# A change to a kernel

A Trainium2 kernel in raw Bass. Each change is traced through the code before it is run; then its result is given, and at the end why.

## The inputs

From the reference program:

~~~python
kernel_name = 'mk_dlrm_tower_d1_rec_r8_18cb6b'
~~~

The reference program's inputs, by name, type and shape:

~~~text
dense_ctx: float32 [2048, 16]
ids: int32 [2048, 32]
tbl_0: float32 [125000, 16]
tbl_1: float32 [12500, 16]
tbl_2: float32 [1000, 16]
tbl_3: float32 [1000, 16]
tbl_4: float32 [12500, 16]
tbl_5: float32 [1250, 16]
tbl_6: float32 [125000, 16]
tbl_7: float32 [12500, 16]
tbl_8: float32 [1000, 16]
tbl_9: float32 [1250, 16]
tbl_10: float32 [1250, 16]
tbl_11: float32 [1000, 16]
tbl_12: float32 [1250, 16]
tbl_13: float32 [1250, 16]
tbl_14: float32 [1250, 16]
tbl_15: float32 [125000, 16]
tbl_16: float32 [1000, 16]
tbl_17: float32 [125000, 16]
tbl_18: float32 [1250, 16]
tbl_19: float32 [12500, 16]
tbl_20: float32 [12500, 16]
tbl_21: float32 [1000, 16]
tbl_22: float32 [1000, 16]
tbl_23: float32 [12500, 16]
tbl_24: float32 [125000, 16]
tbl_25: float32 [12500, 16]
tbl_26: float32 [1250, 16]
tbl_27: float32 [1250, 16]
tbl_28: float32 [1000, 16]
tbl_29: float32 [125000, 16]
tbl_30: float32 [1000, 16]
tbl_31: float32 [12500, 16]
W_top1: float32 [208, 512]
b_top1: float32 [512]
W_top2: float32 [512, 256]
b_top2: float32 [256]
W_top3: float32 [256, 1]
L0_rec_W0: float32 [32, 32, 64]
L0_rec_W1: float32 [32, 64, 64]
L0_rec_W2: float32 [32, 64, 64]
~~~

## The kernel

This version passes the check below. Lines that stand in the diff are not repeated here, as marked.

~~~python
from contextlib import ExitStack
import concourse.bass as bass
import numpy as np
from concourse import mybir
FP32 = mybir.dt.float32
F32R = mybir.dt.float32r
I32 = mybir.dt.int32
U32 = mybir.dt.uint32
ACT = mybir.ActivationFunctionType
ALU = mybir.AluOpType
AX = mybir.AxisListType
B, M, D, K = 2048, 32, 16, 64
NB = 128
BT = B // NB
BLK = 512
PAIRS = B * D // (2 * BLK)
H1, H2 = 512, 256
ND = 16
SHIFT_TILES = 5
# ... lines 20 to 32 stand in the diff
ORDER = ([(1, t) for t in SEQUENCE[1][:LEAD]]
# ... lines 34 to 47 stand in the diff
    return not is_int(x) or low <= x <= high
class Step:
    def __init__(self, c, k):
        self.c, self.k = c, k
        self.s = UNROLL * c + (STEP0 + k)
# ... lines 53 to 62 stand in the diff
        return (STEP0 + self.k + d) % 2
    def tile_parity(self, d=0):
        return ((STEP0 + self.k + d) // 2) % 2
    def at(self, d):
        if is_int(self.s):
            return peeled(self.s + d) if 0 <= self.s + d <= LAST else None
        return Step(self.c, self.k + d)
    def has(self, layer):
        return within(self.s, 0, PAIRS - 1) if layer == 1 else within(self.s, 1, LAST)
    def unit(self, pos):
        d, pos = pos // SLOTS, pos % SLOTS
        step = self.at(d) if d else self
# ... lines 75 to 81 stand in the diff
        self.first = self.tile == SEQUENCE[self.layer][0]
        self.last = self.tile == SEQUENCE[self.layer][-1]
        s = step.s
        before = sum(step.has(layer) for layer, _ in ORDER[:pos])
# ... lines 86 to 92 stand in the diff
    for s in range(STEP0):
        one_step(None, peeled(s))
    with eng.Fori(0, LOOPS) as c:
        for k in range(UNROLL):
            one_step(c, Step(c, k))
# ... lines 98 to 104 stand in the diff
        def pb(name, shape):
            return ctx.enter_context(nc.psum_tensor(name, shape, FP32))
        def sem(name):
            return ctx.enter_context(nc.semaphore(name))
        ident = sb("ident", [128, 128])
        ident_r = sb("ident_r", [128, 128], F32R)
        rows = sb("rows", [128, NT // 2, 128], F32R)
        sums = sb("sums", [64, SHIFT_TILES, 128], F32R)
# ... lines 113 to 120 stand in the diff
        idx = [sb(f"idx{i}", [128, M], I32) for i in range(2)]
        emb = sb("emb", [128, M, D])
        parts = sb("parts", [128, D, 2, 2, M], F32R)
        x0 = [sb(f"x0_{i}", [128, D * NB], F32R) for i in range(2)]
        sq = [sb(f"sq{i}", [128, 2, BLK]) for i in range(2)]
        xk = {l: [sb(f"x{l}_{i}", [128, 2, BLK]) for i in range(2)] for l in (1, 2)}
        x3 = [sb(f"x3_{i}", [128, BLK]) for i in range(2)]
        prod = sb("prod", [128, PRODS, 2, BLK])
        kept = sb("kept", [128, SINGLE + 2 * DOUBLE, 2, BLK])
# ... lines 130 to 159 stand in the diff
        s_w12 = sem("w12_loaded")
        s_wtop = sem("wtop_loaded")
        s_gather = sem("gathered")
# ... lines 163 to 169 stand in the diff
        s_high = sem("high_ready")
        s_low = sem("low_ready")
        s_ev = sem("event_ready")
# ... lines 173 to 209 stand in the diff
            def load_ids(b, par):
                sp.dma_start(idx[par][:, :], ids[bass.ds(b * NB, NB), :]).then_inc(s_ids[par], 16)
            load_ids(0, 0)
# ... lines 213 to 229 stand in the diff
            sp.dma_start(bt2[:, :], b_top2.rearrange("(k p) -> p k", p=128),
                         allow_slow_non_contiguous=True).then_inc(s_wtop, 16)
            sp.wait_ge(s_gather, 16 * M)
            load_ids(2, 0)
            def tile_traffic(b, par, load):
                if load:
                    sp.wait_ge(s_gather, 16 * M * (b + 2))
                    load_ids(b + 3, 1 - par)
                sp.wait_ge(s_y, b + 1)
                sp.dma_start(out.rearrange("b one -> one b")[:, bass.ds(b * NB, NB)], y[:, bass.ds(b * NB, NB)])\
                    .then_inc(s_out, 16)
            with sp.Fori(0, BT - 4, 2) as b:
                tile_traffic(b, 0, True)
                tile_traffic(b + 1, 1, True)
            for b in range(BT - 4, BT):
                tile_traffic(b, b % 2, b + 3 < BT)
            sp.wait_ge(s_out, 16 * BT)
        @block.gpsimd
        def _(pool):
            def gather(b, par, nth, lo, hi):
                if lo == 0:
                    pool.wait_ge(s_ids[par], 16 * nth)
                    if not is_int(b) or b > 0:
                        pool.wait_ge(s_low, b)
                        pool.wait_ge(s_high, b)
                pool.sem_inc(s_go, 1)
                for m in range(lo, hi):
                    pool.indirect_dma_start(
                        emb[:, m, :], None, tables[m],
                        bass.IndirectOffsetOnAxis(ap=idx[par][:, m:m + 1].bitcast(U32), axis=0)
                    ).then_inc(s_gather, 16)
            def z_of_layer(l, pair, pp, tp, b):
                p = 64 * l
                a_half, b_half = xk[l][pp][0:p, 0, :], xk[l][pp][0:p, 1, :]
                pool.wait_ge(s_x[l], pair + 1)
                if pp == 0:
                    if not is_int(b) or b >= 2:
                        pool.wait_ge(s_half, 3 * (b - 1))
                    pool.tensor_tensor(z[l][tp], a_half, b_half, ALU.add).then_inc(s_z[l], 1)
                else:
                    pool.wait_ge(s_z[l], pair)
                    pool.tensor_tensor(z[l][tp], z[l][tp], a_half, ALU.add).then_inc(s_zm[l], 1)
                    pool.wait_ge(s_zm[l], b + 1)
                    pool.tensor_tensor(z[l][tp], z[l][tp], b_half, ALU.add).then_inc(s_z[l], 1)
            def z_reduce(b, tp):
                pool.wait_ge(s_x[3], 2 * b + 2)
                pool.tensor_tensor(x3[0][:, :], x3[0][:, :], x3[1][:, :], ALU.add).then_inc(s_z[3], 1)
                pool.wait_ge(s_z[1], 2 * b + 2)
                pool.wait_ge(s_z[2], 2 * b + 2)
                pool.wait_ge(s_z[3], b + 1)
                for l, zl in ((1, z[1][tp]), (2, z[2][tp]), (3, x3[0])):
                    pool.tensor_tensor(zh[l], zl[:, 0:2 * NB], zl[:, 2 * NB:4 * NB], ALU.add).then_inc(s_half, 1)
                pool.wait_ge(s_half, 3 * b + 3)
                pool.tensor_tensor(zr12[:, :], zh[2][:, 0:NB], zh[2][:, NB:2 * NB], ALU.add).then_inc(s_zr, 1)
                pool.tensor_tensor(zr3[:, :], zh[3][:, 0:NB], zh[3][:, NB:2 * NB], ALU.add).then_inc(s_zr, 1)
# ... lines 285 to 290 stand in the diff
            z_of_layer(1, 0, 0, 0, 0)
            def one_step(c, st):
                s, b = st.s, st.b
                if st.odd:
                    if within(b, 1, BT):
# ... lines 296 to 301 stand in the diff
                    if within(b, 2, BT):
                        pool.wait_ge(s_y, b - 1)
                if within(s, 0, PAIRS - 2):
                    z_of_layer(1, s + 1, st.pair_parity(1), st.tile_parity(1), b + st.odd)
                if within(s, 0, PAIRS - 1):
                    z_of_layer(2, s, st.pair_parity(0), st.tile_parity(), b)
# ... lines 308 to 335 stand in the diff
                    act.wait_ge(s_l0, SHIFT_TILES * (pair + 1))
                else:
                    last = (st if layer == 1 else st.at(-1)).unit(ORDER.index((layer, SEQUENCE[layer][-1])))
                    act.wait_ge(s_unit, last.index + 1)
                if nxt == 3:
                    if pp == 0 and not (is_int(pair) and pair < 2):
                        act.wait_ge(s_half, 3 * (st.b - 1))
                    nc.scalar.activation(x3[pp][:, :], acc[2][:, :], ACT.Relu).then_inc(s_x[3], 1)
                    return
                if not is_int(pair) or pair >= 2:
                    user = st.at(-1).unit(ORDER.index((nxt, SEQUENCE[nxt][-1])))
                    act.wait_ge(s_prod, user.index + 1)
                    act.wait_ge(s_z[nxt], pair - 1)
                for half in range(2):
                    for copy in range(2):
# ... lines 351 to 365 stand in the diff
                    nc.scalar.activation(h1[:, :, :], exch[:, :].rearrange("p (m b) -> p m b", b=NB),
                                         ACT.Relu).then_inc(s_taken, 1)
                elif n == 1:
                    for j in range(H2 // 128):
                        last = nc.scalar.activation(h2[:, j, :], exch[:, j * NB:(j + 1) * NB], ACT.Relu,
                                                    bias=bt2[:, j:j + 1])
                    last.then_inc(s_taken, 1)
                else:
                    nc.scalar.copy(y[:, bass.ds(b * NB, NB)], exch[0:1, 0:NB]).then_inc(s_taken, 1)
                    act.wait_ge(s_taken, e + 1)
# ... lines 376 to 447 stand in the diff
                                        emb[:, :, :].rearrange("p m d -> p d m").unsqueeze(2)
                                        .to_broadcast([128, D, 2, M]),
                                        parts[:, :, :, 0, :].bitcast(FP32), ALU.subtract).then_inc(s_low, 1)
            split_low(0)
            def products(q):
# ... lines 453 to 459 stand in the diff
                                        xk[q.layer][q.pp][:, :, :], ALU.mult).then_inc(s_prod, 1)
            def one_step(c, st):
                for slot in range(SLOTS):
                    if slot == SPLIT_LOW_SLOT and not st.odd and within(st.b, 0, BT - 2):
                        split_low(st.b + 1)
                    q = st.unit(slot)
                    if q:
                        products(q)
            run_steps(dve, one_step)
        @block.tensor
# ... lines 470 to 508 stand in the diff
                pe.wait_ge(s_prod, q.index + 1)
                if q.first and not (is_int(q.pair) and q.pair == 0):
                    pe.wait_ge(s_x[q.layer + 1], q.pair)
                for half in range(2):
                    last = mm(acc[q.layer][64 * half:64 * half + 64, :], wk[q.layer][:, q.tile, :],
                              prod[:, q.buf, half, :], start=q.first, stop=q.last)
                last.then_inc(s_unit, 1)
            def mlp1(e, chunks, b):
# ... lines 517 to 528 stand in the diff
                exchange(e)
                for j in range(H2 // 128):
                    for k in range(H1 // 128):
                        last = mm(exch[:, j * NB:(j + 1) * NB], wt2[:, k, j * 128:(j + 1) * 128], h1[:, k, :],
                                  start=k == 0, stop=k == H1 // 128 - 1)
                last.then_inc(s_ev, 1)
            def mlp3(e):
                exchange(e)
                for k in range(H2 // 128):
                    last = mm(exch[0:1, 0:NB], wt3[:, k:k + 1], h2[:, k, :], start=k == 0, stop=k == H2 // 128 - 1)
                last.then_inc(s_ev, 1)
            pe.wait_ge(s_const, 16 * 4)
            pe.wait_ge(s_ones, 1)
            for b in range(BT):
# ... lines 543 to 600 stand in the diff
            mlp3(e + 2)
def kernel(**inputs):
    import numpy as _np
    import concourse.bacc as _bacc
    from concourse import mybir as _mybir
    from concourse.bass_utils import run_bass_kernel_spmd as _run
    nc = _bacc.Bacc("TRN2", target_bir_lowering=False, num_devices=1)
    arrays = {}
    def dram(name, a):
        a = _np.ascontiguousarray(a)
        arrays[f"in_{name}"] = a
        return nc.dram_tensor(f"in_{name}", a.shape, _mybir.dt.from_np(a.dtype), kind="ExternalInput").ap()
    args = {n: dram(n, inputs[n]) for n in inputs}
    p = _np.arange(128)[:, None, None]
    j = _np.arange(NT // 2)[None, :, None]
    q = _np.arange(128)[None, None, :]
    sel_rows = (p % M == 4 * j + 2 * (p // 64) + q // 64).astype(_np.float32)
# ... lines 618 to 628 stand in the diff
~~~

## The check

Each version is built for the chip and then run in the instruction-level simulator with its race detector on. The run must end, and the outputs must be finite and agree with the reference within bounds. A version can fail by a data race, a semaphore race, a deadlock, NaN or inf, wrong values, a read of memory that it has not written, or a refusal by the build. The simulator fills memory that was never written with NaN and refuses most reads of bytes that still belong to an earlier tile.

## Change 1, to the kernel above

~~~diff
--- before.py
+++ after.py
@@ -20,13 +20,12 @@
 NT = M * K // 128
 DOUBLE = 6
 SINGLE = NT - DOUBLE
-BANKS = 4
-PRODS = 4
-BEHIND, AHEAD = 2, 2
+PRODS = 5
+BEHIND, AHEAD = 3, 2
 PREP = D * NB // BLK
-SQUARES = 2 * SHIFT_TILES
 MLP = 3
 STEP0, UNROLL, LOOPS = 3, 4, 6
+FOLD = 128 * (SHIFT_TILES - 1) + M
 LAST = PAIRS
 LEAD = 4
 SEQUENCE = {1: list(range(NT)), 2: list(range(DOUBLE, NT)) + list(range(DOUBLE))}
@@ -34,14 +33,20 @@
          + [x for a, b in zip(SEQUENCE[2][:NT - LEAD], SEQUENCE[1][LEAD:]) for x in ((2, a), (1, b))]
          + [(2, t) for t in SEQUENCE[2][NT - LEAD:]])
 SLOTS = len(ORDER)
-PREP_SLOT = {1 + e: e for e in range(PREP)}
-SQ_SLOT = {6 + 2 * n: (n // 2, n % 2) for n in range(SQUARES)}
-L0_SLOT = {10 + 4 * t: t for t in range(SHIFT_TILES)}
-MLP1_SLOT = {0: (0, 1), 1: (2, 3)}
-MLP2_SLOT, MLP3_SLOT = 3, 5
-X3_SLOT, X1_SLOT, X2_SLOT = 2, 27, 30
+ROWS_SLOT = {p - AHEAD: [p] for p, (layer, _) in enumerate(ORDER) if layer == 1}
+for p in (1, 3):
+    ROWS_SLOT[p - AHEAD - 1] += ROWS_SLOT.pop(p - AHEAD)
+ROWS_SLOT = {slot % SLOTS: [(-(slot // SLOTS), p) for p in ps] for slot, ps in ROWS_SLOT.items()}
+SQ_SLOT = {3 + 4 * t: t for t in range(SHIFT_TILES)}
+L0_SLOT = {7 + 4 * t: t for t in range(SHIFT_TILES)}
+SPLIT_HIGH_SLOT, SPLIT_LOW_SLOT = 17, 20
+PREP_SLOT = {28 + e: e for e in range(PREP)}
 DENSE_SLOT = 20
-SPLIT_HIGH_SLOT, SPLIT_LOW_SLOT = 22, 25
+MLP1_SLOT = {28: (0, 1), 29: (2, 3)}
+MLP2_SLOT, MLP3_SLOT = 31, 1
+X3_SLOT, X1_SLOT, X2_SLOT = 3, 24, 31
+USES = NT + SHIFT_TILES
+USES_BEFORE = SHIFT_TILES + len(ROWS_SLOT[SLOTS - AHEAD])
 def is_int(x):
     return isinstance(x, int)
 def within(x, low, high):
@@ -53,10 +58,34 @@
         self.b = 2 * c + (STEP0 + k) // 2
         self.odd = (STEP0 + k) % 2
         evens = self.b + self.odd
-        mlps = max(evens - 2, 0) if is_int(evens) else evens - 2
-        self.event = (self.b + 1) * (PREP + SQUARES) + evens * SQUARES + mlps * MLP
-        if is_int(self.s) and self.s == LAST:
-            self.event -= PREP + SQUARES
+        self.event = PREP * (evens + 1)
+        if is_int(self.s):
+            self.event = PREP * (min(evens, BT - 1) + 1)
+            self.event += 2 * max(self.b - 1, 0) + max(evens - 2, 0)
+        else:
+            self.event = self.event + (self.b - 1) * 2 + (evens - 2)
+        self.use = USES * self.s + USES_BEFORE
+        self.use_parity = (USES * (STEP0 + k) + USES_BEFORE) % 2
+    def uses(self, slot):
+        n, found = 0, []
+        for t in range(slot + 1):
+            found = []
+            for d, p in ROWS_SLOT.get(t, ()):
+                q = self.unit(p + d * SLOTS)
+                if q:
+                    found.append((q, None, self.use + n, (self.use_parity + n) % 2))
+                    n += 1
+            if t in SQ_SLOT and within(self.s, 0, PAIRS - 2):
+                found.append((None, SQ_SLOT[t], self.use + n, (self.use_parity + n) % 2))
+                n += 1
+        return found
+    def use_of(self, what):
+        if what in (0, 1):
+            return self.use + (what - 2)
+        for slot in range(SLOTS):
+            for q, t, index, _ in self.uses(slot):
+                if (q.pos == what and q.step is self) if q else what == -1 - t:
+                    return index
     def of_parity(self, d):
         return self.c + ((STEP0 + self.k) // 2 + d) // 2 + 1
     def pair_parity(self, d):
@@ -75,7 +104,7 @@
         return Unit(step, pos) if step and step.has(ORDER[pos][0]) else None
 class Unit:
     def __init__(self, step, pos):
-        self.step = step
+        self.step, self.pos = step, pos
         self.layer, self.tile = ORDER[pos]
         d = 0 if self.layer == 1 else -1
         self.pair, self.pp, self.tp = step.s + d, step.pair_parity(d), step.tile_parity(d)
@@ -86,7 +115,6 @@
         self.index = (0 if is_int(s) and s == 0 else 2 * NT * s - NT) + before
         self.buf = before % PRODS
         self.place = self.tile - DOUBLE if self.tile >= DOUBLE else SINGLE + DOUBLE * self.pp + self.tile
-        self.rows = NT * self.pair + self.tile
 def peeled(s):
     return Step((s - STEP0) // UNROLL, (s - STEP0) % UNROLL)
 def run_steps(eng, one_step):
@@ -98,7 +126,7 @@
     for s in range(STEP0 + UNROLL * LOOPS, LAST + 1):
         one_step(None, peeled(s))
 def tower(nc, dense, ids, tables, w_top1, b_top1, w_top2, b_top2, w_top3, w0, w1, w2,
-          sel_rows, sel_sums, identity, out):
+          sel_rows, sel_sums, sel_fold, identity, out):
     with ExitStack() as ctx:
         def sb(name, shape, dt=FP32):
             return ctx.enter_context(nc.sbuf_tensor(name, shape, dt))
@@ -113,8 +141,7 @@
         u = sb("u", [128, SHIFT_TILES, K])
         wk = {1: sb("w1s", [128, NT, K]), 2: sb("w2s", [128, NT, K])}
         wt_a = sb("wt_a", [128, H1])
-        wt_b = sb("wt_b", [128, H1])
-        wt_c = sb("wt_c", [ND + 1, H1])
+        wt_b = sb("wt_b", [K + ND + 1, H1])
         wt2 = sb("wt2", [128, H1 // 128, H2])
         wt3 = sb("wt3", [128, H2 // 128])
         bt2 = sb("bt2", [128, H2 // 128])
@@ -130,30 +157,28 @@
         mixed = sb("mixed", [128, B])
         dense_t = mixed[64:64 + ND + 1, :]
         y = mixed[96:97, :]
-        dense_now = sb("dense_now", [ND + 1, NB])
         z2 = sb("z2", [128, 2, BLK])
         z = {1: [mixed[0:64, i * BLK:(i + 1) * BLK] for i in range(2)], 2: [z2[:, i, :] for i in range(2)]}
         zh23 = sb("zh23", [128, 2, 2 * NB])
         zh = {1: mixed[0:64, 2 * BLK:2 * BLK + 2 * NB], 2: zh23[:, 0, :], 3: zh23[:, 1, :]}
-        zr12, zr3 = sb("zr12", [128, NB]), sb("zr3", [128, NB])
+        zr12, zr3, z3b = sb("zr12", [128, NB]), sb("zr3", [128, NB]), sb("z3b", [K, NB])
+        z3_dense = sb("z3_dense", [K + ND + 1, NB])
         h1 = sb("h1", [128, H1 // 128, NB])
         h2 = sb("h2", [128, H2 // 128, NB])
         def stage(place, p, shape):
             n = int(np.prod(shape))
-            flat = kept[0:p, place:place + 2, :, :].rearrange("p s h n -> p (s h n)")[:, 0:n]
+            flat = kept[0:p, place:place + -(-n // (2 * BLK)), :, :].rearrange("p s h n -> p (s h n)")[:, 0:n]
             return flat.rearrange("p (a b) -> p a b", b=shape[1])
         rows_raw = stage(0, 128, (NT // 2, 128))
         sums_raw = stage(1, 64, (SHIFT_TILES, 128))
-        w0_mh = stage(2, 128, (SHIFT_TILES, K))
-        w0_hm = stage(3, 128, (4, K))
-        w0_pair = stage(4, 128, (4, K))
-        w0_rows = stage(5, M, (M, K))
-        w0_cols = stage(7, M, (M, K))
-        dense_in = stage(9, 128, (BT, ND + 1))
-        w0_sum = sb("w0_sum", [M, 3, K])
+        w0_in = stage(2, 128, (M * M // 128, K))
+        dense_in = stage(3, 128, (BT, ND + 1))
+        fold = stage(4, 128, (M * M // 128, FOLD))
         wide = pb("wide", [128, 2, 2, BLK])
         acc = [pb(f"acc{l}", [128, BLK]) for l in range(3)]
         exch = pb("exch", [128, BLK])
+        first_banks = [exch, acc[1], acc[2], acc[0]]
+        WTOP_DMAS = 6
         s_ids = [sem(f"ids_loaded{i}") for i in range(2)]
         s_const = sem("consts_loaded")
         s_w0 = sem("w0_loaded")
@@ -163,7 +188,7 @@
         s_go = sem("gather_may_start")
         s_sel = sem("selectors_ready")
         s_ones = sem("ones_ready")
-        s_prep = sem("w0_steps")
+        s_fold = sem("w0_folded")
         s_u = sem("u_ready")
         s_dtr = sem("dense_transposed")
         s_dt = sem("dense_t_ready")
@@ -173,37 +198,19 @@
         s_taken = sem("event_taken")
         s_l0 = sem("l0_tile_done")
         s_wide = sem("wide_ready")
+        s_took = sem("wide_taken")
         s_prod = sem("prod_ready")
-        s_keep = sem("rows_kept")
         s_unit = sem("unit_done")
         s_x = {1: sem("x1_ready"), 2: sem("x2_ready"), 3: sem("x3_ready")}
         s_zm = {1: sem("z1_second"), 2: sem("z2_second")}
         s_z = {1: sem("z1_summed"), 2: sem("z2_summed"), 3: sem("z3_summed")}
         s_half = sem("z_halved")
         s_zr = sem("z_reduced")
-        s_dense = sem("dense_now_ready")
+        s_z3b = sem("z3_moved")
+        s_z3 = sem("z3_joined")
+        s_dense = sem("dense_picked")
         s_y = sem("y_ready")
         s_out = sem("out_stored")
-        def bank(e):
-            if not (is_int(e) and e < PREP + SQUARES):
-                return exch[:, :]
-            n = e % (BANKS + 1)
-            return wide[:, n // 2, n % 2, :] if n < BANKS else exch[:, :]
-        w0_flat = w0.rearrange("m h k -> (m h) k")
-        def w0_pieces():
-            for s in range(M // 2 + 1):
-                t, p = s // 4, 32 * (s % 4)
-                for lo, hi, wrap in ((0, M - s, 0), (M - s, M, M)):
-                    if hi == lo:
-                        continue
-                    first = lo * M + lo + s - wrap
-                    n = hi - lo
-                    yield (w0_mh[p + lo:p + hi, t, :], w0_flat[first:first + (M + 1) * (n - 1) + 1:M + 1, :])
-                    if 0 < s < M // 2:
-                        first = (lo + s - wrap) * M + lo
-                        yield (w0_hm[p + lo:p + hi, t, :],
-                               w0_flat[first:first + (M + 1) * (n - 1) + 1:M + 1, :])
-        W0_DMAS = len(list(w0_pieces())) + 2
         block = ctx.enter_context(nc.Block())
         @block.sync
         def _(sp):
@@ -213,17 +220,15 @@
             load_ids(1, 1)
             sp.dma_start(dense_in[:, :, 0:ND], dense.rearrange("(t p) f -> p t f", p=NB)).then_inc(s_const, 16)
             sp.dma_start(ident[:, :], identity).then_inc(s_const, 16)
+            sp.dma_start(sums_raw[:, :, :], sel_sums).then_inc(s_const, 16)
             sp.dma_start(rows_raw[:, :, :], sel_rows).then_inc(s_const, 16)
-            sp.dma_start(sums_raw[:, :, :], sel_sums).then_inc(s_const, 16)
             for l, w in ((1, w1), (2, w2)):
                 for mi in range(2):
                     sp.dma_start(wk[l][64 * mi:64 * mi + 64, :, :],
                                  w.rearrange("(i two) h k -> two h i k", two=2)[mi]).then_inc(s_w12, 16)
             sp.dma_start(wt_a[:, :], w_top1[0:2 * K, :]).then_inc(s_wtop, 16)
-            for h in range(2):
-                sp.dma_start(wt_b[64 * h:64 * h + 64, :], w_top1[2 * K:3 * K, :]).then_inc(s_wtop, 16)
-            sp.dma_start(wt_c[0:ND, :], w_top1[3 * K:3 * K + ND, :]).then_inc(s_wtop, 16)
-            sp.dma_start(wt_c[ND:ND + 1, :], b_top1.rearrange("(a n) -> a n", a=1)).then_inc(s_wtop, 16)
+            sp.dma_start(wt_b[0:K + ND, :], w_top1[2 * K:3 * K + ND, :]).then_inc(s_wtop, 16)
+            sp.dma_start(wt_b[K + ND:K + ND + 1, :], b_top1.rearrange("(a n) -> a n", a=1)).then_inc(s_wtop, 16)
             sp.dma_start(wt2[:, :, :], w_top2.rearrange("(k p) n -> p k n", p=128)).then_inc(s_wtop, 16)
             sp.dma_start(wt3[:, :], w_top3.rearrange("(k p) n -> p (k n)", p=128),
                          allow_slow_non_contiguous=True).then_inc(s_wtop, 16)
@@ -285,6 +290,9 @@
                 pool.wait_ge(s_zr, 3 * b + 2)
                 pool.tensor_tensor(zr12[0:64, :], zh[1][:, 0:NB], zh[1][:, NB:2 * NB], ALU.add).then_inc(s_zr, 1)
                 pool.wait_ge(s_zr, 3 * b + 3)
+            def join_z3(b):
+                pool.wait_ge(s_z3b, b + 1)
+                pool.tensor_tensor(z3_dense[0:K, :], zr3[0:K, :], z3b[:, :], ALU.add).then_inc(s_z3, 1)
             pool.memset(dense_in[:, :, ND:ND + 1], 1.0).then_inc(s_ones, 1)
             gather(0, 0, 1, 0, M)
             gather(1, 1, 1, 0, M // 2)
@@ -296,6 +304,8 @@
                         z_reduce(b - 1, st.tile_parity(-2))
                     if within(b, 0, BT - 3):
                         gather(b + 2, st.tile_parity(), st.of_parity(2), 0, M // 2)
+                    if within(b, 1, BT):
+                        join_z3(b - 1)
                 else:
                     if within(b, 0, BT - 2):
                         gather(b + 1, st.tile_parity(2), None, M // 2, M)
@@ -308,28 +318,28 @@
             run_steps(pool, one_step)
             pool.wait_ge(s_y, BT - 1)
             z_reduce(BT - 1, (BT - 1) % 2)
+            join_z3(BT - 1)
         @block.scalar
         def _(act):
-            for dst, src in w0_pieces():
-                act.dma_start(dst, src).then_inc(s_w0, 16)
-            act.dma_start(w0_rows[:, :, :], w0).then_inc(s_w0, 16)
-            act.dma_start(w0_cols[:, :, :], w0.rearrange("m h k -> h m k")).then_inc(s_w0, 16)
+            act.dma_start(w0_in[:, :, :], w0.rearrange("m h k -> (m h) k").rearrange("(a p) k -> p a k", p=128))\
+                .then_inc(s_w0, 16)
+            act.dma_start(fold[:, :, :], sel_fold).then_inc(s_w0, 16)
             def split_high(b):
                 act.wait_ge(s_gather, 16 * M * (b + 1))
                 nc.scalar.copy(parts[:, :, :, 0, :],
                                emb[:, :, :].rearrange("p m d -> p d m").unsqueeze(2)
                                .to_broadcast([128, D, 2, M])).then_inc(s_high, 1)
-            def prep_event(e, n, tp):
+            def prep_event(e, n, tp, bank):
                 act.wait_ge(s_ev, e + 1)
-                nc.scalar.copy(x0[tp][:, n * BLK:(n + 1) * BLK], bank(e)).then_inc(s_taken, 1)
-            def square_event(e, t, half, pair):
-                p = 128 if t < SHIFT_TILES - 1 else 32
+                nc.scalar.copy(x0[tp][:, n * BLK:(n + 1) * BLK], bank[:, :]).then_inc(s_taken, 1)
+            def square(index, buf, t, pair):
+                p = 128 if t < SHIFT_TILES - 1 else M
                 if t >= 2:
                     act.wait_ge(s_l0, SHIFT_TILES * pair + t - 1)
                 elif not is_int(pair) or pair > 0:
                     act.wait_ge(s_l0, SHIFT_TILES * pair - t)
-                act.wait_ge(s_ev, e + 1)
-                nc.scalar.activation(sq[t % 2][0:p, half, :], bank(e)[0:p, :], ACT.Square).then_inc(s_taken, 1)
+                act.wait_ge(s_wide, index + 1)
+                nc.scalar.activation(sq[t % 2][0:p, :, :], wide[0:p, buf, :, :], ACT.Square).then_inc(s_took, 1)
             def evacuate(layer, st, d):
                 nxt, pair, pp = layer + 1, st.s + d, st.pair_parity(d)
                 if layer == 0:
@@ -351,15 +361,17 @@
                         last = nc.scalar.activation(xk[nxt][pp][64 * copy:64 * copy + 64, half, :],
                                                     acc[layer][64 * half:64 * half + 64, :], ACT.Relu)
                 last.then_inc(s_x[nxt], 1)
-            def keep_rows(q):
+            def keep_rows(index, buf, q):
                 step = q.step if q.tile >= DOUBLE else q.step.at(-1)
                 reader = step and step.unit(ORDER.index((2, q.tile)))
                 if reader:
                     act.wait_ge(s_prod, reader.index + 1)
-                act.wait_ge(s_wide, q.rows + 1)
-                nc.scalar.copy(kept[:, q.place, :, :], wide[:, q.tile % 2, :, :]).then_inc(s_keep, 1)
-            def pick_dense(b):
-                nc.scalar.copy(dense_now[:, :], dense_t[:, bass.ds(b * NB, NB)]).then_inc(s_dense, 1)
+                act.wait_ge(s_wide, index + 1)
+                nc.scalar.copy(kept[:, q.place, :, :], wide[:, buf, :, :]).then_inc(s_took, 1)
+            def mlp_inputs(b):
+                nc.scalar.copy(z3_dense[K:K + ND + 1, :], dense_t[:, bass.ds(b * NB, NB)]).then_inc(s_dense, 1)
+                act.wait_ge(s_zr, 3 * b + 2)
+                nc.scalar.copy(z3b[:, :], zr3[K:2 * K, :]).then_inc(s_z3b, 1)
             def mlp_event(e, n, b):
                 act.wait_ge(s_ev, e + 1)
                 if n == 0:
@@ -376,72 +388,63 @@
                     act.sem_inc(s_y, 1)
             split_high(0)
             for n in range(PREP):
-                prep_event(n, n, 0)
+                prep_event(n, n, 0, first_banks[n])
             for t in range(SHIFT_TILES):
-                for half in range(2):
-                    square_event(PREP + 2 * t + half, t, half, 0)
-            for i in range(AHEAD):
-                keep_rows(peeled(0).unit(i))
+                square(t, t % 2, t, 0)
+            keep_rows(SHIFT_TILES, SHIFT_TILES % 2, peeled(0).unit(0))
             evacuate(0, peeled(0), 0)
-            act.wait_ge(s_wtop, 16 * 8)
+            keep_rows(SHIFT_TILES + 1, (SHIFT_TILES + 1) % 2, peeled(0).unit(1))
+            act.wait_ge(s_wtop, 16 * WTOP_DMAS)
             def one_step(c, st):
                 s, b, e = st.s, st.b, st.event
                 for slot in range(SLOTS):
-                    if st.odd and slot in PREP_SLOT and within(b, 0, BT - 2):
-                        prep_event(e, PREP_SLOT[slot], st.tile_parity(2))
+                    for q, t, index, buf in st.uses(slot):
+                        if q:
+                            keep_rows(index, buf, q)
+                        else:
+                            square(index, buf, t, s + 1)
+                    if not st.odd and within(b, 0, BT - 2):
+                        if slot == SPLIT_HIGH_SLOT:
+                            split_high(b + 1)
+                        if slot in PREP_SLOT:
+                            prep_event(e, PREP_SLOT[slot], st.tile_parity(2), exch)
+                            e = e + 1
+                    if st.odd and within(b, 1, BT):
+                        if slot == DENSE_SLOT:
+                            mlp_inputs(b - 1)
+                        if slot in (max(MLP1_SLOT), MLP2_SLOT):
+                            mlp_event(e, int(slot == MLP2_SLOT), b - 1)
+                            e = e + 1
+                    if not st.odd and slot == MLP3_SLOT and within(b, 2, BT):
+                        mlp_event(e, 2, b - 2)
                         e = e + 1
-                    if slot in SQ_SLOT and within(s, 0, PAIRS - 2):
-                        square_event(e, *SQ_SLOT[slot], s + 1)
-                        e = e + 1
-                    if not st.odd and within(b, 2, BT):
-                        n = {max(MLP1_SLOT): 0, MLP2_SLOT: 1, MLP3_SLOT: 2}.get(slot)
-                        if n is not None:
-                            mlp_event(e, n, b - 2)
-                            e = e + 1
-                    if slot == DENSE_SLOT and st.odd and within(b, 1, BT):
-                        pick_dense(b - 1)
                     if slot == X3_SLOT and within(s, 2, LAST):
                         evacuate(2, st, -2)
+                    if slot == X1_SLOT and within(s, 0, PAIRS - 2):
+                        evacuate(0, st, 1)
                     if slot == X2_SLOT and within(s, 0, PAIRS - 1):
                         evacuate(1, st, 0)
-                    if slot == X1_SLOT and within(s, 0, PAIRS - 2):
-                        evacuate(0, st, 1)
-                    if slot == SPLIT_HIGH_SLOT and not st.odd and within(b, 0, BT - 2):
-                        split_high(b + 1)
-                    ahead = st.unit(slot + AHEAD)
-                    if ahead and ahead.layer == 1:
-                        keep_rows(ahead)
             run_steps(act, one_step)
             act.wait_ge(s_unit, 2 * NT * PAIRS)
             nc.scalar.activation(x3[1][:, :], acc[2][:, :], ACT.Relu).then_inc(s_x[3], 1)
-            pick_dense(BT - 1)
-            e = peeled(LAST).event + MLP
+            mlp_inputs(BT - 1)
+            e = peeled(LAST).event + 1
             for n in range(MLP):
                 mlp_event(e + n, n, BT - 1)
         @block.vector
         def _(dve):
             dve.wait_ge(s_const, 16 * 4)
+            nc.vector.tensor_copy(sums[:, :, :], sums_raw[:, :, :]).then_inc(s_sel, 1)
             nc.vector.tensor_copy(rows[:, :, :], rows_raw[:, :, :]).then_inc(s_sel, 1)
-            nc.vector.tensor_copy(sums[:, :, :], sums_raw[:, :, :]).then_inc(s_sel, 1)
             nc.vector.tensor_copy(ident_r[:, :], ident[:, :]).then_inc(s_sel, 1)
             dve.wait_ge(s_dtr, 1)
             nc.vector.tensor_copy(dense_t, wide[0:ND + 1, :, :, :].rearrange("p a b c -> p (a b c)"))\
                 .then_inc(s_dt, 1)
-            dve.wait_ge(s_w0, 16 * W0_DMAS)
-            nc.vector.tensor_reduce(w0_sum[:, 0, :], w0_rows[:, :, :].rearrange("p h k -> p k h"), AX.X,
-                                    ALU.add).then_inc(s_prep, 1)
-            nc.vector.tensor_reduce(w0_sum[:, 1, :], w0_cols[:, :, :].rearrange("p h k -> p k h"), AX.X,
-                                    ALU.add).then_inc(s_prep, 1)
-            dve.wait_ge(s_prep, 2)
-            nc.vector.tensor_tensor(w0_sum[:, 2, :], w0_sum[:, 0, :], w0_sum[:, 1, :], ALU.add).then_inc(s_prep, 1)
-            dve.wait_ge(s_prep, 3)
-            nc.vector.scalar_tensor_tensor(out=w0_hm[0:M, 0, :], in0=w0_mh[0:M, 0, :], scalar=3.0,
-                                           in1=w0_sum[:, 2, :], op0=ALU.mult, op1=ALU.subtract).then_inc(s_prep, 1)
-            dve.wait_ge(s_prep, 4)
-            nc.vector.tensor_tensor(w0_pair[:, :, :], w0_mh[:, 0:4, :], w0_hm[:, :, :], ALU.add).then_inc(s_prep, 1)
-            dve.wait_ge(s_prep, 5)
-            nc.vector.tensor_scalar(u[:, 0:4, :], w0_pair[:, :, :], 0.5, None, ALU.mult).then_inc(s_u, 1)
-            nc.vector.tensor_scalar(u[0:M, 4, :], w0_mh[0:M, 4, :], 0.5, None, ALU.mult).then_inc(s_u, 1)
+            dve.wait_ge(s_fold, 1)
+            nc.vector.tensor_copy(u[:, 0:SHIFT_TILES - 1, :],
+                                  exch[:, 0:(SHIFT_TILES - 1) * K].rearrange("p (t k) -> p t k", k=K)).then_inc(s_u, 1)
+            nc.vector.tensor_copy(u[0:M, SHIFT_TILES - 1, :],
+                                  exch[0:M, (SHIFT_TILES - 1) * K:SHIFT_TILES * K]).then_inc(s_u, 1)
             def split_low(b):
                 dve.wait_ge(s_high, b + 1)
                 nc.vector.tensor_tensor(parts[:, :, :, 1, :],
@@ -453,7 +456,7 @@
                 if q.first:
                     dve.wait_ge(s_x[q.layer], q.pair + 1)
                 if q.layer == 1:
-                    dve.wait_ge(s_keep, q.rows + 1)
+                    dve.wait_ge(s_took, q.step.use_of(q.pos) + 1)
                 if not is_int(q.index) or q.index >= PRODS:
                     dve.wait_ge(s_unit, q.index - PRODS + 1)
                 nc.vector.tensor_tensor(prod[:, q.buf, :, :], kept[:, q.place, :, :],
@@ -470,39 +473,39 @@
         def _(pe):
             mm = nc.tensor.matmul
             def exchange(e):
-                if not is_int(e) or e >= PREP + SQUARES:
-                    pe.wait_ge(s_taken, e)
-                elif e > BANKS:
-                    pe.wait_ge(s_taken, e - BANKS)
-            def prep_event(e, n, tp, b):
-                exchange(e)
+                pe.wait_ge(s_taken, e)
+            def prep_event(n, b, bank):
                 if n == 0:
                     pe.wait_ge(s_low, b + 1)
                 for i in range(4):
-                    last = mm(bank(e)[:, i * NB:(i + 1) * NB],
+                    last = mm(bank[:, i * NB:(i + 1) * NB],
                               parts[:, 4 * n + i, :, :, :].rearrange("p a b m -> p (a b m)"), ident_r[:, :],
                               start=True, stop=True)
                 last.then_inc(s_ev, 1)
-            def square_event(e, t, half, pp, tp):
-                exchange(e)
-                c = pp * 2 * BLK + half * BLK
-                mm(bank(e), sums[:, t, :], x0[tp][0:64, c:c + BLK], start=True, stop=True).then_inc(s_ev, 1)
-            def l0_tile(e_b, t, pair):
+            def buffer(index):
+                if not is_int(index) or index >= 2:
+                    pe.wait_ge(s_took, index - 1)
+            def sum_fields(index, buf, t, pp, tp):
+                buffer(index)
+                for half in range(2):
+                    c = pp * 2 * BLK + half * BLK
+                    last = mm(wide[:, buf, half, :], sums[:, t, :], x0[tp][0:64, c:c + BLK], start=True, stop=True)
+                last.then_inc(s_wide, 1)
+            def l0_tile(index, t, pair):
                 p = 128 if t < SHIFT_TILES - 1 else M
-                pe.wait_ge(s_taken, e_b + 1)
+                pe.wait_ge(s_took, index + 1)
                 if t == 0 and not (is_int(pair) and pair == 0):
                     pe.wait_ge(s_x[1], pair)
                 for half in range(2):
                     last = mm(acc[0][64 * half:64 * half + 64, :], u[0:p, t, :], sq[t % 2][0:p, half, :],
                               start=t == 0, stop=t == SHIFT_TILES - 1)
                 last.then_inc(s_l0, 1)
-            def repeat_rows(q):
-                if not is_int(q.rows) or q.rows >= 2:
-                    pe.wait_ge(s_keep, q.rows - 1)
+            def repeat_rows(index, buf, q):
+                buffer(index)
                 r = q.tile % 2
                 for half in range(2):
                     c = q.pp * 2 * BLK + half * BLK
-                    last = mm(wide[:, r, half, :], rows[64 * r:64 * r + 64, q.tile // 2, :],
+                    last = mm(wide[:, buf, half, :], rows[64 * r:64 * r + 64, q.tile // 2, :],
                               x0[q.tp][64 * r:64 * r + 64, c:c + BLK], start=True, stop=True)
                 last.then_inc(s_wide, 1)
             def contract(q):
@@ -517,12 +520,12 @@
                 if 0 in chunks:
                     exchange(e)
                     pe.wait_ge(s_zr, 3 * (b + 1))
+                    pe.wait_ge(s_z3, b + 1)
                     pe.wait_ge(s_dense, b + 1)
                 for m in chunks:
                     c = slice(m * 128, (m + 1) * 128)
                     mm(exch[:, c], wt_a[:, c], zr12[:, :], start=True, stop=False)
-                    mm(exch[:, c], wt_b[:, c], zr3[:, :], start=False, stop=False)
-                    last = mm(exch[:, c], wt_c[:, c], dense_now[:, :], start=False, stop=True)
+                    last = mm(exch[:, c], wt_b[:, c], z3_dense[:, :], start=False, stop=True)
                 if H1 // 128 - 1 in chunks:
                     last.then_inc(s_ev, 1)
             def mlp2(e):
@@ -543,58 +546,62 @@
                 last = nc.tensor.transpose(wide[0:ND + 1, b // 8, b // 4 % 2, (b % 4) * NB:(b % 4 + 1) * NB],
                                            dense_in[:, b, :], ident[:, :])
             last.then_inc(s_dtr, 1)
+            pe.wait_ge(s_w0, 16 * 2)
+            for t in range(SHIFT_TILES):
+                p = 128 if t < SHIFT_TILES - 1 else M
+                for a in range(M * M // 128):
+                    last = mm(exch[0:p, t * K:(t + 1) * K], fold[:, a, t * 128:t * 128 + p], w0_in[:, a, :],
+                              start=a == 0, stop=a == M * M // 128 - 1)
+            last.then_inc(s_fold, 1)
+            pe.wait_ge(s_sel, 3)
+            pe.wait_ge(s_u, 2)
+            for n in range(PREP):
+                prep_event(n, 0, first_banks[n])
             pe.wait_ge(s_dt, 1)
-            pe.wait_ge(s_sel, 3)
-            for n in range(PREP):
-                prep_event(n, n, 0, 0)
-            pe.wait_ge(s_u, 2)
-            pe.wait_ge(s_taken, 2)
+            pe.wait_ge(s_taken, PREP)
             for t in range(SHIFT_TILES):
-                for half in range(2):
-                    square_event(PREP + 2 * t + half, t, half, 0, 0)
+                sum_fields(t, t % 2, t, 0, 0)
                 if t:
-                    l0_tile(PREP + 2 * t - 1, t - 1, 0)
-            l0_tile(PREP + SQUARES - 1, SHIFT_TILES - 1, 0)
-            pe.wait_ge(s_taken, PREP + SQUARES)
-            for i in range(AHEAD):
-                repeat_rows(peeled(0).unit(i))
+                    l0_tile(t - 1, t - 1, 0)
+            for i in range(2):
+                repeat_rows(SHIFT_TILES + i, (SHIFT_TILES + i) % 2, peeled(0).unit(i))
+            l0_tile(SHIFT_TILES - 1, SHIFT_TILES - 1, 0)
             pe.wait_ge(s_w12, 16 * 4)
-            pe.wait_ge(s_wtop, 16 * 8)
+            pe.wait_ge(s_wtop, 16 * WTOP_DMAS)
             def one_step(c, st):
                 s, b, e = st.s, st.b, st.event
-                first_square = None
                 for slot in range(SLOTS):
-                    if st.odd and slot in PREP_SLOT and within(b, 0, BT - 2):
-                        prep_event(e, PREP_SLOT[slot], st.tile_parity(2), b + 1)
+                    behind = st.unit(slot - BEHIND)
+                    if behind:
+                        contract(behind)
+                    if slot in L0_SLOT and within(s, 0, PAIRS - 2):
+                        l0_tile(st.use_of(-1 - L0_SLOT[slot]), L0_SLOT[slot], s + 1)
+                    if st.odd and slot == min(SQ_SLOT) and within(b, 0, BT - 2):
+                        pe.wait_ge(s_taken, e)
+                    for q, t, index, buf in st.uses(slot):
+                        if q:
+                            repeat_rows(index, buf, q)
+                        else:
+                            sum_fields(index, buf, t, st.pair_parity(1), st.tile_parity(1))
+                    if not st.odd and slot in PREP_SLOT and within(b, 0, BT - 2):
+                        exchange(e)
+                        prep_event(PREP_SLOT[slot], b + 1, exch)
                         e = e + 1
-                    if slot in SQ_SLOT and within(s, 0, PAIRS - 2):
-                        if first_square is None:
-                            first_square = e
-                        square_event(e, *SQ_SLOT[slot], st.pair_parity(1), st.tile_parity(1))
-                        e = e + 1
-                    if not st.odd and within(b, 2, BT):
+                    if st.odd and within(b, 1, BT):
                         if slot in MLP1_SLOT:
-                            mlp1(e, MLP1_SLOT[slot], b - 2)
+                            mlp1(e, MLP1_SLOT[slot], b - 1)
                             if slot == max(MLP1_SLOT):
                                 e = e + 1
                         if slot == MLP2_SLOT:
                             mlp2(e)
                             e = e + 1
-                        if slot == MLP3_SLOT:
-                            mlp3(e)
-                            e = e + 1
-                    if slot in L0_SLOT and within(s, 0, PAIRS - 2):
-                        t = L0_SLOT[slot]
-                        l0_tile(first_square + 2 * t + 1, t, s + 1)
-                    behind, ahead = st.unit(slot - BEHIND), st.unit(slot + AHEAD)
-                    if behind:
-                        contract(behind)
-                    if ahead and ahead.layer == 1:
-                        repeat_rows(ahead)
+                    if not st.odd and slot == MLP3_SLOT and within(b, 2, BT):
+                        mlp3(e)
+                        e = e + 1
             run_steps(pe, one_step)
             for i in range(BEHIND):
                 contract(peeled(LAST).unit(SLOTS - BEHIND + i))
-            e = peeled(LAST).event + MLP
+            e = peeled(LAST).event + 1
             for chunks in MLP1_SLOT.values():
                 mlp1(e, chunks, BT - 1)
             mlp2(e + 1)
@@ -618,11 +625,19 @@
     p, t = p[:64], _np.arange(SHIFT_TILES)[None, :, None]
     shift = 4 * t + q // M
     sel_sums = ((p % M == q % M) | (p % M == (q % M + shift) % M)).astype(_np.float32)
+    m, h = _np.arange(M)[:, None, None], _np.arange(M)[None, :, None]
+    col = _np.arange(FOLD)[None, None, :]
+    shift, a = col // M, col % M
+    z = (a + shift) % M
+    pair = ((m == a) & (h == z)) | ((m == z) & (h == a) & (shift < M // 2))
+    own = 1.0 * ((m == a) & (h == a)) - 0.5 * ((m == a) ^ (h == a))
+    sel_fold = _np.where(shift == 0, own, 0.5 * pair).astype(_np.float32)
+    sel_fold = sel_fold.reshape(M * M // 128, 128, FOLD).transpose(1, 0, 2)
     out = nc.dram_tensor("out_0", (B, 1), FP32, kind="ExternalOutput").ap()
     tower(nc, args["dense_ctx"], args["ids"], [args[f"tbl_{f}"] for f in range(M)],
           args["W_top1"], args["b_top1"], args["W_top2"], args["b_top2"], args["W_top3"],
           args["L0_rec_W0"], args["L0_rec_W1"], args["L0_rec_W2"],
-          dram("sel_rows", sel_rows), dram("sel_sums", sel_sums),
+          dram("sel_rows", sel_rows), dram("sel_sums", sel_sums), dram("sel_fold", sel_fold),
           dram("identity", _np.eye(128, dtype=_np.float32)), out)
     r = _run(nc, [arrays], core_ids=[0])
     return r.results[0]["out_0"]
~~~

### Trace

1. Hunks in order.
 - Constants: `BANKS`, `SQUARES` go; `PRODS = 5`, `BEHIND, AHEAD = 3, 2`; new `ROWS_SLOT`, `SQ_SLOT`, `L0_SLOT`, MLP slots, `USES`, `USES_BEFORE`.
 - `Step`: new `event`, `use`, `uses`, `use_of`. `Unit`: gains `pos`, loses `rows`; `self.buf = before % PRODS` stays as context.
 - Buffers: `wt_b` [81, 512] absorbs `wt_c`; `z3b`, `z3_dense` are new; `w0_in`, `dense_in`, `fold` are staged in `kept`.
 - Semaphores: `s_prep`, `s_keep` go; `s_fold`, `s_took`, `s_z3b`, `s_z3` come. `w0_pieces` goes.
 - Sync: fewer weight loads. Pool: `join_z3`. Scalar: `square`, `keep_rows(index, buf, q)`, `mlp_inputs`. Vector: `u` is copied from `exch`; products wait on `s_took`. Tensor: `wide` becomes one two-deep ring for squares and rows alike; W0 is folded by matmul.
 - Host: `sel_fold` is built and passed.

2. Slot tables. NT = 16, PAIRS = 32, SLOTS = 32. Layer 1 sits at positions 0-3, 5, 7, ..., 27; layer 2 at 4, 6, ..., 26, 28-31. `ROWS_SLOT` becomes 30: [(1,0),(1,1)], 0: [(0,2),(0,3)], then 3: 5, 5: 7, ..., 25: 27. A full step holds 14 + 2 rows and 5 squares, 21 = `USES`. The prologue uses 0-4 for squares and 5, 6 for rows, 7 = `USES_BEFORE`. For s = 0, `use_of(0)` = 7 - 2 = 5, the index given to `keep_rows(SHIFT_TILES, ...)`. The counts agree.

3. Does the `wide` ring keep its order? Tensor writes use n after `pe.wait_ge(s_took, index - 1)`, so use n-2 is evacuated. Scalar is the only incrementer of `s_took` and walks the same `st.uses(slot)`. Parity: 21·4c is even, so `use_parity` from STEP0 + k matches s. In the prologue, row use 6 needs took 5, the square of use 4, which needs `s_l0` 3, l0 tile 2; that is issued earlier. This closes with `pe.wait_ge(s_took, index - 1)`.

4. Staging. `fold` is 8·544 = 4352 floats, five places, 4-8; `w0_in` has place 2, `dense_in` 3, `sums_raw` 1, `rows_raw` 0. Do early kept rows overwrite them? The first row (tile 0) goes to place 10. Every `keep_rows` waits on `s_wide`, whose matmuls are issued after the fold matmuls and after `pe.wait_ge(s_sel, 3)`; the Trainium skill (TensorE: Matmul & The Clock Gate) states that matmuls start and complete in program order. Closed.

5. First banks and the fold. The fold fills 5·64 columns of `exch`, 1280 bytes, one bank, with each group finished before the next starts. `prep_event(0)` reuses `exch` after `pe.wait_ge(s_u, 2)`. `acc[0]` is used by prep 3 and then by `l0_tile`, after `pe.wait_ge(s_taken, PREP)`. The dense transposes in `wide` are read before `s_dt`, which Tensor waits for. Closed.

6. Event count. Before even step b there are 4(b+1) preps, 2(b-1) mlp1/mlp2 events and b-2 mlp3 events, which is the formula for `event`. Even steps run mlp3 at slot 1 and preps at 28-31; both queues follow that order. Closed.

7. z3 joining. Scalar writes `z3_dense[64:81]` and `z3b`; Pool writes `z3_dense[0:64]` after `s_z3b`. Matmul reads all 81 rows after `s_z3` and `s_dense`. The next write by Scalar follows its own wait for the previous mlp1 event. Pool's join is held by the later `s_z3b`. Closed.

8. Product ring. Vector writes `prod[:, q.buf, :, :]`, guarded by `dve.wait_ge(s_unit, q.index - PRODS + 1)`. That guard assumes the previous user of a buffer is exactly five indices back. But `buf` is `before % PRODS`, where `before` counts from the start of the step, while `index` is `2 * NT * s - NT + before`. With four buffers, 32 % 4 = 0 and the two agree. With five, 32 % 5 = 2. Does the ring then shift at each step boundary?

9. Step 0 into step 1. Step 0 has layer 1 only, 16 units, so index 15 has buf 0, and index 16 (step 1, position 0) also has buf 0. The guard asks for `s_unit` ≥ 12 only. However, unit 16 also waits for the `s_took` of its row, used at slot 30 of step 0. At slot 30 Tensor first runs `contract` on position 27, index 15, then `repeat_rows`. In-order matmuls order that read before unit 16's write. This boundary is saved.

10. Step 1 into step 2. Step 1 indices are 16-47. Position 30 is index 46, buf 30 % 5 = 0; position 31 is index 47, buf 1. Step 2 position 0 is index 48, buf 0; position 1 is index 49, buf 1. Before writing unit 48 Vector waits for:
 - `s_x[1]`, from Scalar's slot 24 of step 1;
 - `s_took` for the row used at slot 30 of step 1;
 - `s_unit` ≥ 44, that is, units up to 43.

 Unit 43 is position 27, which Tensor contracts at slot 30. Unit 46 is contracted at slot 33, slot 1 of step 2.

11. Can another path order unit 48's write after unit 46's contraction? Before slot 1, Tensor contracts 44 at slot 31 and 45 at slot 0, then repeats rows 2 and 3 of step 2. The buffer wait of row 3 needs row 1 kept, which is later than the row 0 kept that Vector needs. The `s_x[1]` evacuation depends on l0 tiles up to slot 23. None of these waits is on `s_unit` past 44. Vector does units 46, 47, 48 in queue order; nothing makes it pause for Tensor's reading of 46.

12. So Vector's write of `prod` buffer 0 for unit 48 and Tensor's read of buffer 0 in `contract` of unit 46 are unordered. Unit 49 into buffer 1 has the guard `s_unit` ≥ 45 against reader 47, equally open. The same pairs recur at every later boundary between full steps.

13. Remaining places. `wt_b` has 64 + 16 + 1 = 81 rows, all written by two loads counted in `WTOP_DMAS = 6` (wt_a, two for wt_b, wt2, wt3, bt2). `s_w0` reaches 32 from two loads. `z3b` moves partitions 64-127 to 0-63 on Scalar, starting at quadrant bounds. No stall appears: `use_of` targets precede the waits.

14. Weighing. The slot, event and `wide` counts close. The product ring is broken: five buffers with a per-step modulus, guarded by a global distance of five. The earliest exposed pair is units 46 and 48 at the start of step 2, unordered on any schedule, which a race detector reports before values are compared. Wrong values would be the sequel. The forecast is a data race on `prod`.

Verdict before the run: it fails with a data race (chance of passing: 4 in 100).

### Result

The version failed with a data race.

~~~text
RaceCondition: Single-core race (core 0)
WRITE(prod) without proper synchronization with prior op WRITE(prod) which is DVE instruction #55, but this WRITE is only synchronized with DVE instructions through #52.
Prior Instruction I-2694 : DVE TensorTensor wait:S[unit_done]>=42 out=[dt.float32@prod_set:[[5120, 128], [1, 1024]]] in=[dt.float32@kept_set+14336:[[22528, 128], [1, 1024]], dt.float32@x2_0_set:[[1024, 128], [1, 1024]]] op=AluOpType.mult  update:S[prod_ready]++1
Current Instruction I-2700 : DVE TensorTensor wait:S[unit_done]>=44 out=[dt.float32@prod_set:[[5120, 128], [1, 1024]]] in=[dt.float32@kept_set+10240:[[22528, 128], [1, 1024]], dt.float32@x1_0_set:[[1024, 128], [1, 1024]]] op=AluOpType.mult  update:S[prod_ready]++1
~~~

## Trying a fix

Steps 8 to 12 found it: prior I-2694 (`unit_done` >= 42) is unit 46, current I-2700 (>= 44) unit 48, both at `prod` offset 0. DVE #55 is unit 46, #52 unit 43. `PRODS = 5` is at fault; the ring length must divide 16 and 32, and eight buffers cost 12 KiB more.

~~~diff
--- before.py
+++ after.py
@@ -21,5 +21,5 @@
 DOUBLE = 6
 SINGLE = NT - DOUBLE
-PRODS = 5
+PRODS = 4
 BEHIND, AHEAD = 3, 2
 PREP = D * NB // BLK
~~~

With four buffers, `before % PRODS` equals `index % PRODS` in every step, so the guard names the true previous user, four units back, at both kinds of boundary. `BEHIND` stays 3: Tensor contracts position p - 4 at slot p - 1, ahead of position p at slot p + 3, so no cycle of waits appears. SBUF use falls. The remaining risk is a second race that the early stop hid, in the z3 join or the new event order. Chance of passing: 85 in 100.

The patched version passed the check.

The run confirms that a ring of four cures the fault for the check; the patched version was not run on a chip. It also orders Tensor's read of unit 46 before the buffer is written again. It gives up the fifth buffer but keeps `BEHIND` at 3. "must divide 16 and 32" holds only while the buffer and guard formulas stay: a guard that worked out the boundary's previous user could keep five.

## Why change 1 failed

The rule comes from the code's arithmetic: `self.buf = before % PRODS` restarts with each step, while the guard counts back `PRODS` along the running index, so the two agree only if each step's number of units is a multiple of `PRODS`. The first kernel had the same `buf` line, and its `PRODS = 4` protected it.

On a chip. This kernel was not run on a chip.

The trace in hindsight. The forecast of a data race on `prod` was right. Steps 8, 10, 11 and 12 decided it, and they hold. Step 12 named the unordered read by Tensor against Vector's later write; the message names the two Vector writes of the same units, so the cause is the same and the reported pair differs. Step 9's finding that the first boundary is saved agrees with where the report starts. The second pair, 47 and 49, no longer shares a buffer in the patched version: with four, 49 follows 45. Its pass also bears out, as far as the check goes, what the trace found on the `wide` ring, the staging, the event counts and the z3 join.

To carry over, for the check. When a change resizes a ring whose buffer number restarts each step while its guard uses a running index, check that the units per step divide evenly by the new size, and if not, work out the previous user of each buffer at the boundary.
